# A change to a kernel

A Trainium2 kernel in Tile for eight cores. Each change is traced through the code before it is run; then its result is given, and at the end why.

## The inputs

From the reference program:

~~~python
kernel_name = 'mk_adaln_d1_jaxref_r8_32950c'
~~~

The reference program's inputs, by name, type and shape, before any split over the cores:

~~~text
L0_attn_x: bfloat16 [8, 512, 128]
L0_attn_w_q: bfloat16 [8, 8, 16]
L0_attn_w_k: bfloat16 [8, 8, 16]
L0_attn_w_v: bfloat16 [8, 8, 16]
L0_ffn_gate_w: bfloat16 [128, 32]
L0_ffn_shared_gate_w: bfloat16 [128, 256]
L0_ffn_shared_up_w: bfloat16 [128, 256]
L0_ffn_shared_down_w: bfloat16 [256, 128]
L0_ffn_routed_gate_w: bfloat16 [32, 128, 256]
L0_ffn_routed_up_w: bfloat16 [32, 128, 256]
L0_ffn_routed_down_w: bfloat16 [32, 256, 128]
L0_c: bfloat16 [8, 128]
L0_wmod: bfloat16 [128, 768]
~~~

## The kernel

This version passes the check below.

~~~python
import ml_dtypes
import numpy as np
from concourse import bass, mybir
F32 = mybir.dt.float32
BF16 = mybir.dt.bfloat16
F16 = mybir.dt.float16
ALU = mybir.AluOpType
ACT = mybir.ActivationFunctionType
AX = mybir.AxisListType
GROUPS = [list(range(8))]
T, D, E, FF, NT = 512, 128, 32, 256, 4
C = 32
NG = E * C // 128
ALL = ("core_a", "core_b", "hbm")
def input_shard_spec():
    return {"L0_attn_x": (ALL, None, None), "L0_c": (ALL, None)}
def _tables():
    half = D // 2
    inv = (1.0 / 10000.0 ** (np.arange(half, dtype=np.float32) / np.float32(half))).astype(np.float32)
    ang = np.arange(T, dtype=np.float32)[:, None] * inv[None, :]
    cos, sin = np.cos(ang), np.sin(ang)
    cosT = np.repeat(cos.T, 2, axis=0)
    sinT = np.repeat(sin.T, 2, axis=0).copy()
    sinT[0::2] *= -1.0
    rope = np.stack([cosT, sinT], axis=1).astype(np.float32)
    i = np.arange(128)
    ident = np.eye(128, dtype=np.float32)
    mask = np.where(i[None, :] > i[:, None], -1e30, 0.0).astype(np.float32)
    tri = (i[:, None] < i[None, :]).astype(np.float32)
    ones = np.ones((128, 128), np.float32)
    blk = (i[:, None] % 16 == i[None, :] % 16).astype(np.float32)
    e32 = np.broadcast_to(np.tile(np.arange(E) * C, NT)[None, :], (128, NT * E))
    bfc = np.stack([ident, mask, tri, ones, blk, e32], axis=1).astype(ml_dtypes.bfloat16)
    f16c = np.concatenate([np.broadcast_to(np.arange(E * C)[None, :], (128, E * C)), ident], axis=1).astype(np.float16)
    f32c = np.concatenate(
        [ident, i[:, None] + 128.0 * np.arange(NG)[None, :], np.broadcast_to(32.0 - np.arange(E), (128, E)), np.full((128, 4), -0.5)],
        axis=1,
    ).astype(np.float32)
    return rope, bfc, f16c, f32c
def kernel(tc, ins, outs):
    nc = tc.nc
    V, A, P, S, G = nc.vector, nc.scalar, nc.tensor, nc.sync, nc.gpsimd
    x, c = ins["L0_attn_x"], ins["L0_c"]
    out = outs[0]
    rope_np, bfc_np, f16c_np, f32c_np = _tables()
    rope_d = nc.inline_tensor(rope_np, name="rope_tab")
    bfc_d = nc.inline_tensor(bfc_np, name="bf_tab")
    f16c_d = nc.inline_tensor(f16c_np, name="f16_tab")
    f32c_d = nc.inline_tensor(f32c_np, name="f32_tab")
    with (
        tc.sbuf_pool(name="const", bufs=1) as K,
        tc.sbuf_pool(name="work", bufs=4) as W,
        tc.psum_pool(name="ps", bufs=1) as PS,
    ):
        x_sb = K.tile([128, NT, D], BF16, name="x_sb")
        S.dma_start(out=x_sb[:], in_=x[0].rearrange("(i p) d -> p i d", p=128))
        c_col = K.tile([128, 1], BF16, name="c_col")
        with nc.allow_non_contiguous_dma("column"):
            A.dma_start(out=c_col[:], in_=c[:, :].rearrange("o d -> d o"))
        wmod = K.tile([128, 6 * D], BF16, name="wmod")
        A.dma_start(out=wmod[:], in_=ins["L0_wmod"][:, :])
        f32c = K.tile([128, 128 + NG + E + 4], F32, name="f32c")
        S.dma_start(out=f32c[:], in_=f32c_d[:, :])
        bfc = K.tile([128, 6, 128], BF16, name="bfc")
        S.dma_start(out=bfc[:], in_=bfc_d[:, :, :])
        wraw = K.tile([128, 3, 128], BF16, name="wraw")
        for n, nm in enumerate("qkv"):
            w = ins["L0_attn_w_" + nm]
            src = w[:, :, :].rearrange("q d h -> q (d h)").unsqueeze(1).broadcast_to([8, 16, 128])
            for q in range(8):
                eng = S if (q + n) % 2 else A
                eng.dma_start(out=wraw[16 * q : 16 * q + 16, n, :], in_=src[q])
        rope = K.tile([128, 2, T], F32, name="rope")
        S.dma_start(out=rope[:], in_=rope_d[:, :, :])
        gatew = K.tile([128, E], BF16, name="gatew")
        S.dma_start(out=gatew[:], in_=ins["L0_ffn_gate_w"][:, :])
        f16c = K.tile([128, E * C + 128], F16, name="f16c")
        S.dma_start(out=f16c[:], in_=f16c_d[:, :])
        sgu = K.tile([128, 2, FF], BF16, name="sgu")
        S.dma_start(out=sgu[:, 0, :], in_=ins["L0_ffn_shared_gate_w"][:, :])
        S.dma_start(out=sgu[:, 1, :], in_=ins["L0_ffn_shared_up_w"][:, :])
        sdn = K.tile([128, 2, D], BF16, name="sdn")
        S.dma_start(out=sdn[:], in_=ins["L0_ffn_shared_down_w"][:, :].rearrange("(j p) d -> p j d", p=128))
        wgu, wdn = [], []
        for g in range(NG):
            gu = K.tile([128, 4, 2, FF], BF16, name=f"wgu{g}")
            dn = K.tile([128, 4, 2, D], BF16, name=f"wdn{g}")
            es = slice(4 * g, 4 * g + 4)
            S.dma_start(out=gu[:, :, 0, :], in_=ins["L0_ffn_routed_gate_w"][es].rearrange("e h f -> h e f"))
            S.dma_start(out=gu[:, :, 1, :], in_=ins["L0_ffn_routed_up_w"][es].rearrange("e h f -> h e f"))
            S.dma_start(out=dn[:], in_=ins["L0_ffn_routed_down_w"][es].rearrange("e (p j) d -> p e j d", j=2))
            wgu.append(gu)
            wdn.append(dn)
        identf = f32c[:, 0:128]
        iotac = f32c[:, 128 : 128 + NG]
        revio = f32c[:, 128 + NG : 128 + NG + E]
        mhalf = f32c[:, 128 + NG + E : 128 + NG + E + 4]
        identb, maskb, tri, ones, blk, e32 = (bfc[:, i, :] for i in range(6))
        iota_s = f16c[:, 0 : E * C]
        ident16 = f16c[:, E * C :]
        th = K.tile([128, 1], F32, name="th")
        A.activation(th[:], c_col[:], ACT.Tanh, scale=0.5)
        sc2 = K.tile([128, 1], F32, name="sc2")
        V.scalar_tensor_tensor(sc2[:], th[:], 1.0, c_col[:], ALU.add, ALU.mult)
        schl = K.tile([128, 2], BF16, name="schl")
        V.tensor_scalar(schl[:, 0:1], sc2[:], 0.5, None, ALU.mult)
        V.scalar_tensor_tensor(schl[:, 1:2], sc2[:], 0.5, schl[:, 0:1], ALU.mult, ALU.subtract)
        mcol_ps = PS.tile([128, 6], F32, name="mcol_ps", tag="sm", bufs=2)
        for i in range(6):
            for h in range(2):
                P.matmul(mcol_ps[:, i : i + 1], wmod[:, 128 * i : 128 * i + 128], schl[:, h : h + 1], start=(h == 0), stop=(h == 1))
        mcol = K.tile([128, 6], F32, name="mcol")
        V.tensor_copy(mcol[:], mcol_ps[:])
        V.tensor_scalar(mcol[:, 1:2], mcol_ps[:, 1:2], 1.0, None, ALU.add)
        V.tensor_scalar(mcol[:, 4:5], mcol_ps[:, 4:5], 1.0, None, ALU.add)
        scb = K.tile([128, 2, 128], BF16, name="scb")
        V.tensor_copy(scb[:], schl[:].unsqueeze(2).broadcast_to([128, 2, 128]))
        mrow_ps = PS.tile([128, 512], F32, name="mrow_ps", tag="big", bufs=4)
        for h in range(2):
            P.matmul(mrow_ps[:], scb[:, h, :], wmod[:, 256:768], start=(h == 0), stop=(h == 1))
        mrow = K.tile([128, 4, 128], F32, name="mrow")
        A.copy(mrow[:], mrow_ps[:].rearrange("p (a d) -> p a d", a=4))
        V.tensor_scalar(mrow[:, 2, :], mrow[:, 2, :], 1.0, None, ALU.add)
        for gi in (0, 3):
            sg = W.tile([128, 128], F32, name="sg")
            V.tensor_scalar(sg[:], mrow[:, gi, :], 0.0, 2.0, ALU.is_ge, ALU.mult)
            ab = W.tile([128, 128], F32, name="ab")
            A.activation(ab[:], mrow[:, gi, :], ACT.Abs)
            V.tensor_scalar(ab[:], ab[:], 0.25, None, ALU.max)
            V.scalar_tensor_tensor(mrow[:, gi, :], sg[:], -1.0, ab[:], ALU.add, ALU.mult)
        ga_r, sb_r, cb1_r, gb_r = (mrow[:, i, :] for i in range(4))
        wf = K.tile([128, 5, 128], F32, name="wf")
        for n, dst, sw in ((0, 0, 1), (1, 2, 3)):
            G.tensor_tensor(wf[:, dst, :], wraw[:, n, :], blk, ALU.mult)
            wv = wf[:, sw, :].rearrange("p (i two) -> p i two", two=2)
            rv = wf[:, dst, :].rearrange("p (i two) -> p i two", two=2)
            G.tensor_copy(wv[:, :, 0:1], rv[:, :, 1:2])
            G.tensor_copy(wv[:, :, 1:2], rv[:, :, 0:1])
        G.tensor_tensor(wf[:, 4, :], wraw[:, 2, :], blk, ALU.mult)
        G.tensor_tensor(wf[:, 4, :], wf[:, 4, :], ga_r, ALU.mult)
        sdng = K.tile([128, 2, D], BF16, name="sdng")
        G.tensor_tensor(sdng[:], sdn[:], gb_r.unsqueeze(1).broadcast_to([128, 2, 128]), ALU.mult)
        def norm(src, i, mv, rstd):
            st = W.tile([128, 6], F32, name="st")
            V.bn_stats(st[:], src)
            V.bn_aggr(mv[:, i, :], st[:])
            ve = W.tile([128, 1], F32, name="ve")
            V.tensor_scalar(ve[:], mv[:, i, 1:2], 1e-5, None, ALU.add)
            G.tensor_tensor(rstd[:, i : i + 1], ve[:], mhalf[:, 0:1], ALU.pow)
            xn = W.tile([128, D], F32, name="xn")
            V.tensor_scalar(xn[:], src, mv[:, i, 0:1], rstd[:, i : i + 1], ALU.subtract, ALU.mult)
            return xn
        mv1 = K.tile([128, NT, 2], F32, name="mv1")
        rs1 = K.tile([128, NT], F32, name="rs1")
        qT, kT, v_sb = [], [], []
        for i in range(NT):
            xn = norm(x_sb[:, i, :], i, mv1, rs1)
            tp = PS.tile([128, 128], F32, name="tp", tag="sm", bufs=2)
            P.transpose(tp[:], xn[:], identf)
            hT = W.tile([128, 128], F32, name="hT")
            A.activation(hT[:], tp[:], ACT.Identity, bias=mcol[:, 0:1], scale=mcol[:, 1:2])
            pj = PS.tile([128, 4, 128], F32, name="pj", tag="big", bufs=4)
            for m in range(4):
                P.matmul(pj[:, m, :], wf[:, m, :], hT[:], start=True, stop=True)
            vp = PS.tile([128, 128], F32, name="vp", tag="sm", bufs=2)
            P.matmul(vp[:], hT[:], wf[:, 4, :], start=True, stop=True)
            vt = K.tile([128, 128], F32, name=f"v{i}")
            A.copy(vt[:], vp[:])
            v_sb.append(vt)
            ts = slice(128 * i, 128 * i + 128)
            pv = pj[:].rearrange("p (a b) t -> p a b t", b=2)
            t1 = W.tile([128, 2, 128], F32, name="t1")
            V.tensor_tensor(t1[:], pv[:, :, 0, :], rope[:, 0:1, ts].broadcast_to([128, 2, 128]), ALU.mult)
            t2 = W.tile([128, 2, 128], F32, name="t2")
            V.tensor_tensor(t2[:], pv[:, :, 1, :], rope[:, 1:2, ts].broadcast_to([128, 2, 128]), ALU.mult)
            qt = K.tile([128, 128], F32, name=f"q{i}")
            kt = K.tile([128, 128], F32, name=f"k{i}")
            G.tensor_tensor(qt[:], t1[:, 0, :], t2[:, 0, :], ALU.add)
            G.tensor_tensor(kt[:], t1[:, 1, :], t2[:, 1, :], ALU.add)
            qT.append(qt)
            kT.append(kt)
        gamma = 1.0 / float(np.sqrt(np.float32(D)))
        mv2 = K.tile([128, NT, 2], F32, name="mv2")
        rs2 = K.tile([128, NT], F32, name="rs2")
        x1 = K.tile([128, NT, D], F32, name="x1")
        h2 = K.tile([128, NT, D], BF16, name="h2")
        hTb = K.tile([128, NT, 128], BF16, name="hTb")
        lg_ps = PS.tile([128, NT, E], F32, name="lg_ps", tag="acc", bufs=1)
        for i in range(NT):
            sp = PS.tile([128, (i + 1) * 128], F32, name="sp", tag="big", bufs=4)
            for j in range(i + 1):
                P.matmul(sp[:, 128 * j : 128 * j + 128], qT[i][:], kT[j][:], start=True, stop=(j < i))
            P.matmul(sp[:, 128 * i : 128 * i + 128], identb, maskb, start=False, stop=True)
            mx = W.tile([128, 1], F32, name="mx")
            V.reduce_max(mx[:], sp[:], axis=AX.X)
            nm = W.tile([128, 1], F32, name="nm")
            V.tensor_scalar(nm[:], mx[:], -gamma, None, ALU.mult)
            pe = W.tile([128, 512], F32, name="pe")
            l = W.tile([128, 1], F32, name="l")
            A.activation(pe[:, : (i + 1) * 128], sp[:], ACT.Exp, bias=nm[:], scale=gamma, accum_out=l[:])
            pt_ps = PS.tile([128, (i + 1) * 128], F32, name="pt_ps", tag="big", bufs=4)
            for j in range(i + 1):
                P.transpose(pt_ps[:, 128 * j : 128 * j + 128], pe[:, 128 * j : 128 * j + 128], identf)
            pT = W.tile([128, 512], F32, name="pT")
            V.tensor_copy(pT[:, : (i + 1) * 128], pt_ps[:])
            y_ps = PS.tile([128, 128], F32, name="y_ps", tag="sm", bufs=2)
            for j in range(i + 1):
                P.matmul(y_ps[:], pT[:, 128 * j : 128 * j + 128], v_sb[j][:], start=(j == 0), stop=(j == i))
            rl = W.tile([128, 1], F32, name="rl")
            V.reciprocal(rl[:], l[:])
            V.scalar_tensor_tensor(x1[:, i, :], y_ps[:], rl[:], x_sb[:, i, :], ALU.mult, ALU.add)
            xn = norm(x1[:, i, :], i, mv2, rs2)
            ht = W.tile([128, D], F32, name="ht")
            G.tensor_tensor(ht[:], xn[:], cb1_r, ALU.mult)
            G.tensor_tensor(h2[:, i, :], ht[:], sb_r, ALU.add)
            tp = PS.tile([128, 128], F32, name="tp", tag="sm", bufs=2)
            P.transpose(tp[:], xn[:], identf)
            hf = W.tile([128, 128], F32, name="hf")
            A.activation(hf[:], tp[:], ACT.Identity, bias=mcol[:, 3:4], scale=mcol[:, 4:5])
            V.tensor_copy(hTb[:, i, :], hf[:])
            hlo = W.tile([128, 128], BF16, name="hlo")
            V.tensor_tensor(hlo[:], hf[:], hTb[:, i, :], ALU.subtract)
            P.matmul(lg_ps[:, i, :], hTb[:, i, :], gatew[:], start=True, stop=False)
            P.matmul(lg_ps[:, i, :], hlo[:], gatew[:], start=False, stop=True)
        lmax = K.tile([128, NT], F32, name="lmax")
        V.tensor_reduce(lmax[:], lg_ps[:], AX.X, ALU.max)
        eq = K.tile([128, NT, E], F32, name="eq")
        V.tensor_tensor(eq[:], lg_ps[:], lmax[:].unsqueeze(2).broadcast_to([128, NT, E]), ALU.is_equal)
        rv3 = revio.unsqueeze(1).broadcast_to([128, NT, E])
        V.tensor_tensor(eq[:], eq[:], rv3, ALU.mult)
        fi = K.tile([128, NT], F32, name="fi")
        V.tensor_reduce(fi[:], eq[:], AX.X, ALU.max)
        oh = K.tile([128, NT, E], BF16, name="oh")
        V.tensor_tensor(oh[:], rv3, fi[:].unsqueeze(2).broadcast_to([128, NT, E]), ALU.is_equal)
        score = K.tile([128, NT], F32, name="score")
        A.activation(score[:], lmax[:], ACT.Tanh, scale=0.5)
        V.tensor_scalar(score[:], score[:], 1.0, 0.5, ALU.add, ALU.mult)
        cum = PS.tile([128, NT, E], F32, name="cum", tag="sm", bufs=2)
        cumf = cum[:].rearrange("p i e -> p (i e)")
        P.matmul(cumf, identb, e32, start=True, stop=False)
        P.matmul(cumf, tri, oh[:].rearrange("p i e -> p (i e)"), start=False, stop=False)
        for j in range(NT - 1):
            n = NT - 1 - j
            P.matmul(cum[:, j + 1 :, :], ones, oh[:, j : j + 1, :].broadcast_to([128, n, E]), start=False, stop=(j == NT - 2))
        sl = K.tile([128, NT, E], F32, name="sl")
        V.tensor_tensor(sl[:], cum[:], oh[:], ALU.mult)
        slot = K.tile([128, NT], F32, name="slot")
        V.tensor_reduce(slot[:], sl[:], AX.X, ALU.add)
        xs_ps = [PS.tile([128, 512], F32, name=f"xs_ps{h}", tag="big", bufs=4) for h in range(2)]
        for i in range(NT):
            pg = W.tile([128, E * C], BF16, name="pg")
            V.tensor_scalar(pg[:], iota_s, slot[:, i : i + 1], score[:, i : i + 1], ALU.is_equal, ALU.mult)
            for h in range(2):
                P.matmul(xs_ps[h][:], h2[:, i, :], pg[:, 512 * h : 512 * h + 512], start=(i == 0), stop=(i == NT - 1))
        xsT = K.tile([128, E * C], BF16, name="xsT")
        V.tensor_copy(xsT[:, 0:512], xs_ps[0][:])
        A.copy(xsT[:, 512:1024], xs_ps[1][:])
        srow = PS.tile([128, NT, 128], F32, name="srow", tag="big", bufs=4)
        for i in range(NT):
            dg = W.tile([128, 128], F16, name="dg")
            V.tensor_scalar(dg[:], ident16, slot[:, i : i + 1], None, ALU.mult)
            ones16 = W.tile([128, 128], F16, name="ones16")
            G.memset(ones16[:], 1.0)
            P.matmul(srow[:, i, :], ones16[:], dg[:], start=True, stop=True)
        srow_sb = K.tile([128, T], F16, name="srow_sb")
        A.copy(srow_sb[:], srow[:].rearrange("p i t -> p (i t)"))
        acc = PS.tile([128, NT, 128], F32, name="acc_ps", tag="acc", bufs=1)
        accf = acc[:].rearrange("p i d -> p (i d)")
        zero = K.tile([1, 512], BF16, name="zero")
        G.memset(zero[:], 0.0)
        P.matmul(accf, zero[:, 0:128], zero[:], start=True, stop=False, skip_group_check=True)
        hTf = hTb[:].rearrange("p i t -> p (i t)")
        for j in range(2):
            gp = PS.tile([128, T], F32, name="gp", tag="big", bufs=4)
            up = PS.tile([128, T], F32, name="up", tag="big", bufs=4)
            P.matmul(gp[:], sgu[:, 0, 128 * j : 128 * j + 128], hTf, start=True, stop=True)
            P.matmul(up[:], sgu[:, 1, 128 * j : 128 * j + 128], hTf, start=True, stop=True)
            sg = W.tile([128, T], BF16, name="sgl")
            A.activation(sg[:], gp[:], ACT.Silu)
            at = W.tile([128, T], BF16, name="at")
            V.tensor_tensor(at[:], up[:], sg[:], ALU.mult)
            for i in range(NT):
                P.matmul(acc[:, i, :], at[:, 128 * i : 128 * i + 128], sdng[:, j, :], start=False, stop=False, skip_group_check=True)
        for g in range(NG):
            gu = PS.tile([128, 2, FF], F32, name="gu", tag="big", bufs=4)
            for j in range(4):
                P.matmul(gu[32 * j : 32 * j + 32, :, :], xsT[:, 128 * g + 32 * j : 128 * g + 32 * j + 32], wgu[g][:, j, :, :], start=True, stop=True)
            sg = W.tile([128, FF], BF16, name="sgr")
            A.activation(sg[:], gu[:, 0, :], ACT.Silu)
            av = W.tile([128, FF], BF16, name="av")
            V.tensor_tensor(av[:], gu[:, 1, :], sg[:], ALU.mult)
            tpb = PS.tile([128, 2, 128], BF16, name="tpb", tag="sm", bufs=2)
            avv = av[:].rearrange("p (f j) -> p f j", j=2)
            for j in range(2):
                P.transpose(tpb[:, j, :], avv[:, :, j], identb)
            aT = W.tile([128, 2, 128], BF16, name="aT")
            A.copy(aT[:], tpb[:])
            dp = PS.tile([128, D], F32, name="dp", tag="sm", bufs=2)
            for j in range(4):
                for f in range(2):
                    P.matmul(dp[32 * j : 32 * j + 32, :], aT[:, f, 32 * j : 32 * j + 32], wdn[g][:, j, f, :], start=(f == 0), stop=(f == 1))
            og = W.tile([128, D], BF16, name="og")
            V.tensor_tensor(og[:], dp[:], gb_r, ALU.mult)
            ptg = W.tile([128, T], BF16, name="ptg")
            V.tensor_scalar(ptg[:], srow_sb[:], iotac[:, g : g + 1], None, ALU.is_equal)
            for i in range(NT):
                P.matmul(acc[:, i, :], ptg[:, 128 * i : 128 * i + 128], og[:], start=False, stop=(g == NG - 1), skip_group_check=True)
        mine = K.tile([128, NT * D], BF16, name="mine")
        V.tensor_tensor(mine[:], accf, x1[:].rearrange("p i d -> p (i d)"), ALU.add)
        every = K.tile([128, 8, NT * D], BF16, name="every")
        with tc.collective(replica_groups=GROUPS, shared_outs=[every[:]], sems=1) as cc:
            (recv,) = cc.sems
            inc = cc.remote_dma_broadcast_einops(every[:], mine[:], remote_sem=recv, repeat="R p f -> S p R f")
            cc.wait_inc(recv, inc, acquire=[every[:]])
        S.dma_start(
            out=out[:, :, :].rearrange("r (i p) d -> p r i d", p=128),
            in_=every[:].rearrange("p r (i d) -> p r i d", i=NT),
        )
~~~

## The check

Each version is built for the chip and then run in the instruction-level simulator with its race detector on. The run must end, and the outputs must be finite and agree with the reference within bounds. A version can fail by a data race, a semaphore race, a deadlock, NaN or inf, wrong values, a read of memory that it has not written, or a refusal by the build. The simulator fills memory that was never written with NaN and refuses most reads of bytes that still belong to an earlier tile. Tile gives a tile its slot at its first write; tiles of one tag take their slots in the order in which the code first writes them, while other ready work may be reordered; a deadlock over slots is found when the kernel is built.

## Change 1, to the kernel above

~~~diff
--- before.py
+++ after.py
@@ -10,10 +10,21 @@
 GROUPS = [list(range(8))]
 T, D, E, FF, NT = 512, 128, 32, 256, 4
 C = 32
+CS = C + 1
+OFF = 2048
 NG = E * C // 128
 ALL = ("core_a", "core_b", "hbm")
+ORDER = (1, 3, 2, 0)
 def input_shard_spec():
     return {"L0_attn_x": (ALL, None, None), "L0_c": (ALL, None)}
+def _pack(parts):
+    cols, spans, at = [], {}, 0
+    for name, a in parts:
+        raw = np.ascontiguousarray(a).view(np.uint16).reshape(128, -1)
+        spans[name] = (at, at + raw.shape[1])
+        at += raw.shape[1]
+        cols.append(raw)
+    return np.concatenate(cols, axis=1).view(ml_dtypes.bfloat16), spans
 def _tables():
     half = D // 2
     inv = (1.0 / 10000.0 ** (np.arange(half, dtype=np.float32) / np.float32(half))).astype(np.float32)
@@ -22,60 +33,73 @@
     cosT = np.repeat(cos.T, 2, axis=0)
     sinT = np.repeat(sin.T, 2, axis=0).copy()
     sinT[0::2] *= -1.0
-    rope = np.stack([cosT, sinT], axis=1).astype(np.float32)
+    rope = np.stack([cosT, sinT], axis=1).astype(np.float32) * np.float32(float(D) ** -0.25)
+    rope = rope.reshape(128, 2, 2, 256).transpose(2, 0, 1, 3).copy()
     i = np.arange(128)
+    bf = ml_dtypes.bfloat16
     ident = np.eye(128, dtype=np.float32)
-    mask = np.where(i[None, :] > i[:, None], -1e30, 0.0).astype(np.float32)
-    tri = (i[:, None] < i[None, :]).astype(np.float32)
-    ones = np.ones((128, 128), np.float32)
-    blk = (i[:, None] % 16 == i[None, :] % 16).astype(np.float32)
-    e32 = np.broadcast_to(np.tile(np.arange(E) * C, NT)[None, :], (128, NT * E))
-    bfc = np.stack([ident, mask, tri, ones, blk, e32], axis=1).astype(ml_dtypes.bfloat16)
-    f16c = np.concatenate([np.broadcast_to(np.arange(E * C)[None, :], (128, E * C)), ident], axis=1).astype(np.float16)
-    f32c = np.concatenate(
-        [ident, i[:, None] + 128.0 * np.arange(NG)[None, :], np.broadcast_to(32.0 - np.arange(E), (128, E)), np.full((128, 4), -0.5)],
-        axis=1,
-    ).astype(np.float32)
-    return rope, bfc, f16c, f32c
+    sel = np.zeros((128, 128), np.float32)
+    sel[:8] = i[None, :] // 16 == np.arange(8)[:, None]
+    a = _pack(
+        [
+            ("identf", ident),
+            ("identb", ident.astype(bf)),
+            ("ident16", ident.astype(np.float16)),
+            ("blk", (i[:, None] % 16 == i[None, :] % 16).astype(bf)),
+            ("sel", sel.astype(bf)),
+            ("mhalf", np.full((128, 4), -0.5, np.float32)),
+        ]
+    )
+    es = np.arange(E)
+    slots = (es[:, None] * CS + np.arange(C)[None, :]).reshape(-1) - OFF
+    b = _pack(
+        [
+            ("mask", np.where(i[None, :] > i[:, None], -1e30, 0.0).astype(bf)),
+            ("tri", (i[:, None] < i[None, :]).astype(bf)),
+            ("ones", np.ones((128, 128), bf)),
+            ("cen", (ident - 1.0 / 128.0).astype(np.float32)),
+            ("e33", np.broadcast_to((es * CS).astype(np.float32), (128, E)).copy()),
+            ("iotac", slots.reshape(NG, 128).T.astype(np.float32).copy()),
+            ("iotas", np.broadcast_to(slots.astype(np.float16), (128, E * C)).copy()),
+            ("ones16", np.ones((128, 128), np.float16)),
+        ]
+    )
+    return rope, a, b
 def kernel(tc, ins, outs):
     nc = tc.nc
     V, A, P, S, G = nc.vector, nc.scalar, nc.tensor, nc.sync, nc.gpsimd
     x, c = ins["L0_attn_x"], ins["L0_c"]
     out = outs[0]
-    rope_np, bfc_np, f16c_np, f32c_np = _tables()
+    rope_np, (ca_np, ca_s), (cb_np, cb_s) = _tables()
     rope_d = nc.inline_tensor(rope_np, name="rope_tab")
-    bfc_d = nc.inline_tensor(bfc_np, name="bf_tab")
-    f16c_d = nc.inline_tensor(f16c_np, name="f16_tab")
-    f32c_d = nc.inline_tensor(f32c_np, name="f32_tab")
+    ca_d = nc.inline_tensor(ca_np, name="ca_tab")
+    cb_d = nc.inline_tensor(cb_np, name="cb_tab")
     with (
         tc.sbuf_pool(name="const", bufs=1) as K,
         tc.sbuf_pool(name="work", bufs=4) as W,
         tc.psum_pool(name="ps", bufs=1) as PS,
     ):
+        big = lambda shape, dt, name: PS.tile(shape, dt, name=name, tag="big", bufs=3)
+        sm = lambda shape, dt, name: PS.tile(shape, dt, name=name, tag="sm", bufs=2)
         x_sb = K.tile([128, NT, D], BF16, name="x_sb")
         S.dma_start(out=x_sb[:], in_=x[0].rearrange("(i p) d -> p i d", p=128))
         c_col = K.tile([128, 1], BF16, name="c_col")
         with nc.allow_non_contiguous_dma("column"):
             A.dma_start(out=c_col[:], in_=c[:, :].rearrange("o d -> d o"))
+        cat = K.tile([128, ca_np.shape[1]], BF16, name="cat")
+        S.dma_start(out=cat[:], in_=ca_d[:, :])
+        wsm = K.tile([8, 3, 128], BF16, name="wsm")
+        for n, nm in enumerate("qkv"):
+            A.dma_start(out=wsm[:, n, :], in_=ins["L0_attn_w_" + nm][:, :, :].rearrange("q d h -> q (d h)"))
         wmod = K.tile([128, 6 * D], BF16, name="wmod")
-        A.dma_start(out=wmod[:], in_=ins["L0_wmod"][:, :])
-        f32c = K.tile([128, 128 + NG + E + 4], F32, name="f32c")
-        S.dma_start(out=f32c[:], in_=f32c_d[:, :])
-        bfc = K.tile([128, 6, 128], BF16, name="bfc")
-        S.dma_start(out=bfc[:], in_=bfc_d[:, :, :])
-        wraw = K.tile([128, 3, 128], BF16, name="wraw")
-        for n, nm in enumerate("qkv"):
-            w = ins["L0_attn_w_" + nm]
-            src = w[:, :, :].rearrange("q d h -> q (d h)").unsqueeze(1).broadcast_to([8, 16, 128])
-            for q in range(8):
-                eng = S if (q + n) % 2 else A
-                eng.dma_start(out=wraw[16 * q : 16 * q + 16, n, :], in_=src[q])
-        rope = K.tile([128, 2, T], F32, name="rope")
-        S.dma_start(out=rope[:], in_=rope_d[:, :, :])
+        S.dma_start(out=wmod[:], in_=ins["L0_wmod"][:, :])
+        rope = K.tile([128, 2, 2, 256], F32, name="rope")
+        for h in range(2):
+            S.dma_start(out=rope[:, h, :, :], in_=rope_d[h])
+        cbt = K.tile([128, cb_np.shape[1]], BF16, name="cbt")
+        S.dma_start(out=cbt[:], in_=cb_d[:, :])
         gatew = K.tile([128, E], BF16, name="gatew")
         S.dma_start(out=gatew[:], in_=ins["L0_ffn_gate_w"][:, :])
-        f16c = K.tile([128, E * C + 128], F16, name="f16c")
-        S.dma_start(out=f16c[:], in_=f16c_d[:, :])
         sgu = K.tile([128, 2, FF], BF16, name="sgu")
         S.dma_start(out=sgu[:, 0, :], in_=ins["L0_ffn_shared_gate_w"][:, :])
         S.dma_start(out=sgu[:, 1, :], in_=ins["L0_ffn_shared_up_w"][:, :])
@@ -91,13 +115,16 @@
             S.dma_start(out=dn[:], in_=ins["L0_ffn_routed_down_w"][es].rearrange("e (p j) d -> p e j d", j=2))
             wgu.append(gu)
             wdn.append(dn)
-        identf = f32c[:, 0:128]
-        iotac = f32c[:, 128 : 128 + NG]
-        revio = f32c[:, 128 + NG : 128 + NG + E]
-        mhalf = f32c[:, 128 + NG + E : 128 + NG + E + 4]
-        identb, maskb, tri, ones, blk, e32 = (bfc[:, i, :] for i in range(6))
-        iota_s = f16c[:, 0 : E * C]
-        ident16 = f16c[:, E * C :]
+        def view(t, spans, name, dt=BF16):
+            lo, hi = spans[name]
+            ap = t[:, lo:hi]
+            return ap if dt == BF16 else ap.bitcast(dt)
+        identf, identb, ident16 = view(cat, ca_s, "identf", F32), view(cat, ca_s, "identb"), view(cat, ca_s, "ident16", F16)
+        blk, sel, mhalf = view(cat, ca_s, "blk"), view(cat, ca_s, "sel"), view(cat, ca_s, "mhalf", F32)
+        maskb, tri, ones = view(cbt, cb_s, "mask"), view(cbt, cb_s, "tri"), view(cbt, cb_s, "ones")
+        cen, e33, iotac = view(cbt, cb_s, "cen", F32), view(cbt, cb_s, "e33", F32), view(cbt, cb_s, "iotac", F32)
+        iota_s, ones16 = view(cbt, cb_s, "iotas", F16), view(cbt, cb_s, "ones16", F16)
+        A.preload_act_table(ACT.Exp)
         th = K.tile([128, 1], F32, name="th")
         A.activation(th[:], c_col[:], ACT.Tanh, scale=0.5)
         sc2 = K.tile([128, 1], F32, name="sc2")
@@ -105,163 +132,199 @@
         schl = K.tile([128, 2], BF16, name="schl")
         V.tensor_scalar(schl[:, 0:1], sc2[:], 0.5, None, ALU.mult)
         V.scalar_tensor_tensor(schl[:, 1:2], sc2[:], 0.5, schl[:, 0:1], ALU.mult, ALU.subtract)
-        mcol_ps = PS.tile([128, 6], F32, name="mcol_ps", tag="sm", bufs=2)
+        mcol_ps = sm([128, 6], F32, "mcol_ps")
         for i in range(6):
             for h in range(2):
                 P.matmul(mcol_ps[:, i : i + 1], wmod[:, 128 * i : 128 * i + 128], schl[:, h : h + 1], start=(h == 0), stop=(h == 1))
         mcol = K.tile([128, 6], F32, name="mcol")
         V.tensor_copy(mcol[:], mcol_ps[:])
-        V.tensor_scalar(mcol[:, 1:2], mcol_ps[:, 1:2], 1.0, None, ALU.add)
-        V.tensor_scalar(mcol[:, 4:5], mcol_ps[:, 4:5], 1.0, None, ALU.add)
+        mc3 = mcol[:].rearrange("p (a b) -> p a b", a=2)[:, :, 1:2]
+        V.tensor_scalar(mc3, mc3, 1.0, None, ALU.add)
+        wx_ps = big([128, 3, 128], F32, "wx_ps")
+        P.matmul(wx_ps[:], sel[0:8, :], wsm[:], start=True, stop=True)
+        wb = K.tile([128, 5, 128], BF16, name="wb")
+        wqk = wb[:, 0:4, :].rearrange("p (n s) c -> p n s c", s=2)
+        V.tensor_tensor(wqk[:, :, 0, :], wx_ps[:, 0:2, :], blk.unsqueeze(1).broadcast_to([128, 2, 128]), ALU.mult)
+        src = wqk[:, :, 0, :].rearrange("p n (i two) -> p n i two", two=2)
+        dst = wqk[:, :, 1, :].rearrange("p n (i two) -> p n i two", two=2)
+        for s in range(2):
+            G.tensor_copy(dst[:, :, :, s : s + 1], src[:, :, :, 1 - s : 2 - s])
+        V.tensor_tensor(wb[:, 4, :], wx_ps[:, 2, :], blk, ALU.mult)
         scb = K.tile([128, 2, 128], BF16, name="scb")
-        V.tensor_copy(scb[:], schl[:].unsqueeze(2).broadcast_to([128, 2, 128]))
-        mrow_ps = PS.tile([128, 512], F32, name="mrow_ps", tag="big", bufs=4)
+        G.tensor_copy(scb[:], schl[:].unsqueeze(2).broadcast_to([128, 2, 128]))
+        mrow_ps = big([128, 512], F32, "mrow_ps")
         for h in range(2):
             P.matmul(mrow_ps[:], scb[:, h, :], wmod[:, 256:768], start=(h == 0), stop=(h == 1))
         mrow = K.tile([128, 4, 128], F32, name="mrow")
         A.copy(mrow[:], mrow_ps[:].rearrange("p (a d) -> p a d", a=4))
-        V.tensor_scalar(mrow[:, 2, :], mrow[:, 2, :], 1.0, None, ALU.add)
-        for gi in (0, 3):
-            sg = W.tile([128, 128], F32, name="sg")
-            V.tensor_scalar(sg[:], mrow[:, gi, :], 0.0, 2.0, ALU.is_ge, ALU.mult)
-            ab = W.tile([128, 128], F32, name="ab")
-            A.activation(ab[:], mrow[:, gi, :], ACT.Abs)
-            V.tensor_scalar(ab[:], ab[:], 0.25, None, ALU.max)
-            V.scalar_tensor_tensor(mrow[:, gi, :], sg[:], -1.0, ab[:], ALU.add, ALU.mult)
-        ga_r, sb_r, cb1_r, gb_r = (mrow[:, i, :] for i in range(4))
-        wf = K.tile([128, 5, 128], F32, name="wf")
-        for n, dst, sw in ((0, 0, 1), (1, 2, 3)):
-            G.tensor_tensor(wf[:, dst, :], wraw[:, n, :], blk, ALU.mult)
-            wv = wf[:, sw, :].rearrange("p (i two) -> p i two", two=2)
-            rv = wf[:, dst, :].rearrange("p (i two) -> p i two", two=2)
-            G.tensor_copy(wv[:, :, 0:1], rv[:, :, 1:2])
-            G.tensor_copy(wv[:, :, 1:2], rv[:, :, 0:1])
-        G.tensor_tensor(wf[:, 4, :], wraw[:, 2, :], blk, ALU.mult)
-        G.tensor_tensor(wf[:, 4, :], wf[:, 4, :], ga_r, ALU.mult)
-        sdng = K.tile([128, 2, D], BF16, name="sdng")
-        G.tensor_tensor(sdng[:], sdn[:], gb_r.unsqueeze(1).broadcast_to([128, 2, 128]), ALU.mult)
-        def norm(src, i, mv, rstd):
+        clamp = K.tile([128, 2, 128], F32, name="clamp")
+        mg = mrow[:, 0:4:3, :]
+        sgn = K.tile([128, 2, 128], F32, name="sgn")
+        V.tensor_scalar(sgn[:], mg, 0.0, 2.0, ALU.is_ge, ALU.mult)
+        ab = K.tile([128, 2, 128], F32, name="ab")
+        V.scalar_tensor_tensor(ab[:], mg, -1.0, mg, ALU.mult, ALU.max)
+        V.tensor_scalar(ab[:], ab[:], 0.25, None, ALU.max)
+        V.scalar_tensor_tensor(clamp[:], sgn[:], -1.0, ab[:], ALU.add, ALU.mult)
+        ga_r, gb_r = clamp[:, 0, :], clamp[:, 1, :]
+        sb_r, cb_r = mrow[:, 1, :], mrow[:, 2, :]
+        G.tensor_scalar(cb_r, cb_r, 1.0, None, ALU.add)
+        def stats(src, i, mv, ve):
             st = W.tile([128, 6], F32, name="st")
             V.bn_stats(st[:], src)
             V.bn_aggr(mv[:, i, :], st[:])
-            ve = W.tile([128, 1], F32, name="ve")
-            V.tensor_scalar(ve[:], mv[:, i, 1:2], 1e-5, None, ALU.add)
-            G.tensor_tensor(rstd[:, i : i + 1], ve[:], mhalf[:, 0:1], ALU.pow)
-            xn = W.tile([128, D], F32, name="xn")
-            V.tensor_scalar(xn[:], src, mv[:, i, 0:1], rstd[:, i : i + 1], ALU.subtract, ALU.mult)
-            return xn
+            V.tensor_scalar(ve[:, i : i + 1], mv[:, i, 1:2], 1e-5, None, ALU.add)
         mv1 = K.tile([128, NT, 2], F32, name="mv1")
+        ve1 = K.tile([128, NT], F32, name="ve1")
         rs1 = K.tile([128, NT], F32, name="rs1")
-        qT, kT, v_sb = [], [], []
-        for i in range(NT):
-            xn = norm(x_sb[:, i, :], i, mv1, rs1)
-            tp = PS.tile([128, 128], F32, name="tp", tag="sm", bufs=2)
-            P.transpose(tp[:], xn[:], identf)
-            hT = W.tile([128, 128], F32, name="hT")
+        qT, kT, vhi, vlo = [], [], [], []
+        for h in range(2):
+            for i in (2 * h, 2 * h + 1):
+                stats(x_sb[:, i, :], i, mv1, ve1)
+            hs = slice(2 * h, 2 * h + 2)
+            G.tensor_tensor(rs1[:, hs], ve1[:, hs], mhalf[:, 0:2], ALU.pow)
+            tp = sm([128, 256], F32, "tp")
+            for k in range(2):
+                i = 2 * h + k
+                xn = W.tile([128, D], F32, name="xn")
+                V.tensor_scalar(xn[:], x_sb[:, i, :], mv1[:, i, 0:1], rs1[:, i : i + 1], ALU.subtract, ALU.mult)
+                P.transpose(tp[:, 128 * k : 128 * k + 128], xn[:], identf)
+            hT = W.tile([128, 256], F32, name="hT")
             A.activation(hT[:], tp[:], ACT.Identity, bias=mcol[:, 0:1], scale=mcol[:, 1:2])
-            pj = PS.tile([128, 4, 128], F32, name="pj", tag="big", bufs=4)
-            for m in range(4):
-                P.matmul(pj[:, m, :], wf[:, m, :], hT[:], start=True, stop=True)
-            vp = PS.tile([128, 128], F32, name="vp", tag="sm", bufs=2)
-            P.matmul(vp[:], hT[:], wf[:, 4, :], start=True, stop=True)
-            vt = K.tile([128, 128], F32, name=f"v{i}")
-            A.copy(vt[:], vp[:])
-            v_sb.append(vt)
+            hh = W.tile([128, 256], BF16, name="hh")
+            V.tensor_copy(hh[:], hT[:])
+            hl = W.tile([128, 256], BF16, name="hl")
+            V.tensor_tensor(hl[:], hT[:], hh[:], ALU.subtract)
+            for n, lst in ((0, qT), (1, kT)):
+                pj = big([128, 2, 256], F32, "pj")
+                for s in range(2):
+                    P.matmul(pj[:, s, :], wb[:, 2 * n + s, :], hh[:], start=True, stop=False)
+                    P.matmul(pj[:, s, :], wb[:, 2 * n + s, :], hl[:], start=False, stop=True)
+                t1 = W.tile([128, 2, 256], F32, name="t1")
+                V.tensor_tensor(t1[:], pj[:], rope[:, h, :, :], ALU.mult)
+                qt = K.tile([128, 256], F32, name=f"qk{n}{h}")
+                G.tensor_tensor(qt[:], t1[:, 0, :], t1[:, 1, :], ALU.add)
+                lst.append(qt)
+            for k in range(2):
+                i = 2 * h + k
+                ts = slice(128 * k, 128 * k + 128)
+                vp = sm([128, 128], F32, "vp")
+                P.matmul(vp[:], hh[:, ts], wb[:, 4, :], start=True, stop=False)
+                P.matmul(vp[:], hl[:, ts], wb[:, 4, :], start=False, stop=True)
+                v32 = W.tile([128, 128], F32, name="v32")
+                V.tensor_tensor(v32[:], vp[:], ga_r, ALU.mult)
+                vh = K.tile([128, 129], F16, name=f"vh{i}")
+                G.memset(vh[:, 128:129], 1.0)
+                A.copy(vh[:, 0:128], v32[:])
+                vl = K.tile([128, 128], F16, name=f"vl{i}")
+                G.tensor_tensor(vl[:], v32[:], vh[:, 0:128], ALU.subtract)
+                vhi.append(vh)
+                vlo.append(vl)
+        g1 = K.tile([128, E], F32, name="g1")
+        V.tensor_scalar(g1[:], gatew[:], mcol[:, 4:5], None, ALU.mult)
+        g2_ps = sm([128, E], F32, "g2_ps")
+        P.matmul(g2_ps[:], cen, g1[:], start=True, stop=True)
+        ghl = K.tile([128, 2, E], BF16, name="ghl")
+        V.tensor_copy(ghl[:, 0, :], g2_ps[:])
+        V.tensor_tensor(ghl[:, 1, :], g2_ps[:], ghl[:, 0, :], ALU.subtract)
+        sbb = K.tile([128, 2, 128], BF16, name="sbb")
+        sb_b = mcol[:, 3:4].broadcast_to([128, 128])
+        V.tensor_copy(sbb[:, 0, :], sb_b)
+        V.tensor_tensor(sbb[:, 1, :], sb_b, sbb[:, 0, :], ALU.subtract)
+        g0_ps = sm([128, E], F32, "g0_ps")
+        for h in range(2):
+            P.matmul(g0_ps[:], sbb[:, h, :], gatew[:], start=(h == 0), stop=(h == 1))
+        g0 = K.tile([128, E], F32, name="g0")
+        V.tensor_copy(g0[:], g0_ps[:])
+        sdng = K.tile([128, 2, D], BF16, name="sdng")
+        G.tensor_tensor(sdng[:], sdn[:], gb_r.unsqueeze(1).broadcast_to([128, 2, 128]), ALU.mult)
+        mv2 = K.tile([128, NT, 2], F32, name="mv2")
+        ve2 = K.tile([128, NT], F32, name="ve2")
+        rs2 = K.tile([128, NT], F32, name="rs2")
+        x1hl = K.tile([128, 2, T], BF16, name="x1hl")
+        h2 = K.tile([128, NT, D], BF16, name="h2")
+        slot = K.tile([128, NT], F32, name="slot")
+        score = K.tile([128, NT], F32, name="score")
+        oh = K.tile([128, NT, E], BF16, name="oh")
+        lgc = PS.tile([128, NT, 2, E], F32, name="lgc", tag="acc", bufs=1)
+        xs_ps = [PS.tile([128, 512], F32, name=f"xs_ps{h}", tag=f"xs{h}", bufs=1) for h in range(2)]
+        exps = []
+        for at, i in enumerate(ORDER):
+            n = i + 1
+            q = qT[i // 2][:, 128 * (i % 2) : 128 * (i % 2) + 128]
+            sp = big([128, n * 128], F32, "sp")
+            for j in range(0, n, 2):
+                w = min(2, n - j) * 128
+                last = j + 2 >= n
+                P.matmul(sp[:, 128 * j : 128 * j + w], q, kT[j // 2][:, 0:w], start=True, stop=not last)
+            P.matmul(sp[:, 128 * i : 128 * n], identb, maskb, start=False, stop=True)
+            nm = W.tile([128, 1], F32, name="nm")
+            V.reduce_max(nm[:], sp[:], axis=AX.X, negate=True)
+            pe = W.tile([128, n * 128], F16, name="pe", tag="pe", padded_shape=[128, 512])
+            exps.append(A.activation(pe[:], sp[:], ACT.Exp, bias=nm[:]))
+            pt_ps = big([128, n * 128], F16, "pt_ps")
+            for j in range(n):
+                P.transpose(pt_ps[:, 128 * j : 128 * j + 128], pe[:, 128 * j : 128 * j + 128], ident16)
+            pT = W.tile([128, n * 128], F16, name="pT", tag="pT", padded_shape=[128, 512])
+            cut = 128 * ((n + 1) // 2)
+            V.tensor_copy(pT[:, 0:cut], pt_ps[:, 0:cut])
+            if n > 1:
+                A.copy(pT[:, cut:], pt_ps[:, cut:])
+            y = sm([128, 129], F32, "y")
+            for j in range(n):
+                P.matmul(y[:], pT[:, 128 * j : 128 * j + 128], vhi[j][:], start=(j == 0), stop=False)
+                P.matmul(y[:, 0:128], pT[:, 128 * j : 128 * j + 128], vlo[j][:], start=False, stop=(j == n - 1))
+            rl = W.tile([128, 1], F32, name="rl")
+            V.reciprocal(rl[:], y[:, 128:129])
+            x1 = W.tile([128, D], F32, name="x1")
+            V.scalar_tensor_tensor(x1[:], y[:, 0:128], rl[:], x_sb[:, i, :], ALU.mult, ALU.add)
+            stats(x1[:], i, mv2, ve2)
+            G.tensor_tensor(rs2[:, i : i + 1], ve2[:, i : i + 1], mhalf[:, 0:1], ALU.pow)
+            tp2 = sm([128, 128], F32, "tp2")
+            P.transpose(tp2[:], x1[:], identf)
             ts = slice(128 * i, 128 * i + 128)
-            pv = pj[:].rearrange("p (a b) t -> p a b t", b=2)
-            t1 = W.tile([128, 2, 128], F32, name="t1")
-            V.tensor_tensor(t1[:], pv[:, :, 0, :], rope[:, 0:1, ts].broadcast_to([128, 2, 128]), ALU.mult)
-            t2 = W.tile([128, 2, 128], F32, name="t2")
-            V.tensor_tensor(t2[:], pv[:, :, 1, :], rope[:, 1:2, ts].broadcast_to([128, 2, 128]), ALU.mult)
-            qt = K.tile([128, 128], F32, name=f"q{i}")
-            kt = K.tile([128, 128], F32, name=f"k{i}")
-            G.tensor_tensor(qt[:], t1[:, 0, :], t2[:, 0, :], ALU.add)
-            G.tensor_tensor(kt[:], t1[:, 1, :], t2[:, 1, :], ALU.add)
-            qT.append(qt)
-            kT.append(kt)
-        gamma = 1.0 / float(np.sqrt(np.float32(D)))
-        mv2 = K.tile([128, NT, 2], F32, name="mv2")
-        rs2 = K.tile([128, NT], F32, name="rs2")
-        x1 = K.tile([128, NT, D], F32, name="x1")
-        h2 = K.tile([128, NT, D], BF16, name="h2")
-        hTb = K.tile([128, NT, 128], BF16, name="hTb")
-        lg_ps = PS.tile([128, NT, E], F32, name="lg_ps", tag="acc", bufs=1)
-        for i in range(NT):
-            sp = PS.tile([128, (i + 1) * 128], F32, name="sp", tag="big", bufs=4)
-            for j in range(i + 1):
-                P.matmul(sp[:, 128 * j : 128 * j + 128], qT[i][:], kT[j][:], start=True, stop=(j < i))
-            P.matmul(sp[:, 128 * i : 128 * i + 128], identb, maskb, start=False, stop=True)
-            mx = W.tile([128, 1], F32, name="mx")
-            V.reduce_max(mx[:], sp[:], axis=AX.X)
-            nm = W.tile([128, 1], F32, name="nm")
-            V.tensor_scalar(nm[:], mx[:], -gamma, None, ALU.mult)
-            pe = W.tile([128, 512], F32, name="pe")
-            l = W.tile([128, 1], F32, name="l")
-            A.activation(pe[:, : (i + 1) * 128], sp[:], ACT.Exp, bias=nm[:], scale=gamma, accum_out=l[:])
-            pt_ps = PS.tile([128, (i + 1) * 128], F32, name="pt_ps", tag="big", bufs=4)
-            for j in range(i + 1):
-                P.transpose(pt_ps[:, 128 * j : 128 * j + 128], pe[:, 128 * j : 128 * j + 128], identf)
-            pT = W.tile([128, 512], F32, name="pT")
-            V.tensor_copy(pT[:, : (i + 1) * 128], pt_ps[:])
-            y_ps = PS.tile([128, 128], F32, name="y_ps", tag="sm", bufs=2)
-            for j in range(i + 1):
-                P.matmul(y_ps[:], pT[:, 128 * j : 128 * j + 128], v_sb[j][:], start=(j == 0), stop=(j == i))
-            rl = W.tile([128, 1], F32, name="rl")
-            V.reciprocal(rl[:], l[:])
-            V.scalar_tensor_tensor(x1[:, i, :], y_ps[:], rl[:], x_sb[:, i, :], ALU.mult, ALU.add)
-            xn = norm(x1[:, i, :], i, mv2, rs2)
+            A.copy(x1hl[:, 0, ts], tp2[:])
+            V.tensor_tensor(x1hl[:, 1, ts], tp2[:], x1hl[:, 0, ts], ALU.subtract)
+            lg = lgc[:, i, 0, :]
+            P.matmul(lg, x1hl[:, 0, ts], ghl[:, 0, :], start=True, stop=False)
+            P.matmul(lg, x1hl[:, 0, ts], ghl[:, 1, :], start=False, stop=False)
+            P.matmul(lg, x1hl[:, 1, ts], ghl[:, 0, :], start=False, stop=True)
+            lgs = W.tile([128, E], F32, name="lgs")
+            V.scalar_tensor_tensor(lgs[:], lg, rs2[:, i : i + 1], g0[:], ALU.mult, ALU.add)
+            lmax = W.tile([128, 1], F32, name="lmax")
+            V.reduce_max(lmax[:], lgs[:], axis=AX.X)
+            V.tensor_scalar(oh[:, i, :], lgs[:], lmax[:], None, ALU.is_equal)
+            cum = lgc[:, i, 1, :]
+            P.matmul(cum, tri, oh[:, i, :], start=True, stop=(at == 0))
+            for k, j in enumerate(ORDER[:at]):
+                P.matmul(cum, ones, oh[:, j, :], start=False, stop=(k == at - 1))
+            ws = W.tile([128, E], F32, name="ws")
+            V.scalar_tensor_tensor(ws[:], oh[:, i, :], -float(OFF), e33, ALU.mult, ALU.add)
+            us = W.tile([128, E], F32, name="us")
+            V.scalar_tensor_tensor(us[:], cum, float(C), ws[:], ALU.min, ALU.add)
+            V.tensor_reduce(slot[:, i : i + 1], us[:], AX.X, ALU.min)
+            tn = W.tile([128, 1], F32, name="tn")
+            A.activation(tn[:], lmax[:], ACT.Tanh, scale=0.5)
+            G.tensor_scalar(score[:, i : i + 1], tn[:], 1.0, 0.5, ALU.add, ALU.mult)
             ht = W.tile([128, D], F32, name="ht")
-            G.tensor_tensor(ht[:], xn[:], cb1_r, ALU.mult)
-            G.tensor_tensor(h2[:, i, :], ht[:], sb_r, ALU.add)
-            tp = PS.tile([128, 128], F32, name="tp", tag="sm", bufs=2)
-            P.transpose(tp[:], xn[:], identf)
-            hf = W.tile([128, 128], F32, name="hf")
-            A.activation(hf[:], tp[:], ACT.Identity, bias=mcol[:, 3:4], scale=mcol[:, 4:5])
-            V.tensor_copy(hTb[:, i, :], hf[:])
-            hlo = W.tile([128, 128], BF16, name="hlo")
-            V.tensor_tensor(hlo[:], hf[:], hTb[:, i, :], ALU.subtract)
-            P.matmul(lg_ps[:, i, :], hTb[:, i, :], gatew[:], start=True, stop=False)
-            P.matmul(lg_ps[:, i, :], hlo[:], gatew[:], start=False, stop=True)
-        lmax = K.tile([128, NT], F32, name="lmax")
-        V.tensor_reduce(lmax[:], lg_ps[:], AX.X, ALU.max)
-        eq = K.tile([128, NT, E], F32, name="eq")
-        V.tensor_tensor(eq[:], lg_ps[:], lmax[:].unsqueeze(2).broadcast_to([128, NT, E]), ALU.is_equal)
-        rv3 = revio.unsqueeze(1).broadcast_to([128, NT, E])
-        V.tensor_tensor(eq[:], eq[:], rv3, ALU.mult)
-        fi = K.tile([128, NT], F32, name="fi")
-        V.tensor_reduce(fi[:], eq[:], AX.X, ALU.max)
-        oh = K.tile([128, NT, E], BF16, name="oh")
-        V.tensor_tensor(oh[:], rv3, fi[:].unsqueeze(2).broadcast_to([128, NT, E]), ALU.is_equal)
-        score = K.tile([128, NT], F32, name="score")
-        A.activation(score[:], lmax[:], ACT.Tanh, scale=0.5)
-        V.tensor_scalar(score[:], score[:], 1.0, 0.5, ALU.add, ALU.mult)
-        cum = PS.tile([128, NT, E], F32, name="cum", tag="sm", bufs=2)
-        cumf = cum[:].rearrange("p i e -> p (i e)")
-        P.matmul(cumf, identb, e32, start=True, stop=False)
-        P.matmul(cumf, tri, oh[:].rearrange("p i e -> p (i e)"), start=False, stop=False)
-        for j in range(NT - 1):
-            n = NT - 1 - j
-            P.matmul(cum[:, j + 1 :, :], ones, oh[:, j : j + 1, :].broadcast_to([128, n, E]), start=False, stop=(j == NT - 2))
-        sl = K.tile([128, NT, E], F32, name="sl")
-        V.tensor_tensor(sl[:], cum[:], oh[:], ALU.mult)
-        slot = K.tile([128, NT], F32, name="slot")
-        V.tensor_reduce(slot[:], sl[:], AX.X, ALU.add)
-        xs_ps = [PS.tile([128, 512], F32, name=f"xs_ps{h}", tag="big", bufs=4) for h in range(2)]
-        for i in range(NT):
+            G.scalar_tensor_tensor(ht[:], x1[:], mv2[:, i, 0:1], cb_r, ALU.subtract, ALU.mult)
+            G.scalar_tensor_tensor(h2[:, i, :], ht[:], rs2[:, i : i + 1], sb_r, ALU.mult, ALU.add)
             pg = W.tile([128, E * C], BF16, name="pg")
             V.tensor_scalar(pg[:], iota_s, slot[:, i : i + 1], score[:, i : i + 1], ALU.is_equal, ALU.mult)
             for h in range(2):
-                P.matmul(xs_ps[h][:], h2[:, i, :], pg[:, 512 * h : 512 * h + 512], start=(i == 0), stop=(i == NT - 1))
+                P.matmul(xs_ps[h][:], h2[:, i, :], pg[:, 512 * h : 512 * h + 512], start=(at == 0), stop=(at == NT - 1))
+        silu = A.preload_act_table(ACT.Silu)
+        for e in exps:
+            tc.add_manual_dep(
+                silu.ins, e.ins.name, mybir.DependencyInfo(mybir.DependencyClass.NoSync, mybir.DependencyReason.DATA), reason="table after exp"
+            )
         xsT = K.tile([128, E * C], BF16, name="xsT")
         V.tensor_copy(xsT[:, 0:512], xs_ps[0][:])
         A.copy(xsT[:, 512:1024], xs_ps[1][:])
-        srow = PS.tile([128, NT, 128], F32, name="srow", tag="big", bufs=4)
+        srow = big([128, NT, 128], F32, "srow")
         for i in range(NT):
             dg = W.tile([128, 128], F16, name="dg")
             V.tensor_scalar(dg[:], ident16, slot[:, i : i + 1], None, ALU.mult)
-            ones16 = W.tile([128, 128], F16, name="ones16")
-            G.memset(ones16[:], 1.0)
-            P.matmul(srow[:, i, :], ones16[:], dg[:], start=True, stop=True)
+            P.matmul(srow[:, i, :], ones16, dg[:], start=True, stop=True)
         srow_sb = K.tile([128, T], F16, name="srow_sb")
         A.copy(srow_sb[:], srow[:].rearrange("p i t -> p (i t)"))
         acc = PS.tile([128, NT, 128], F32, name="acc_ps", tag="acc", bufs=1)
@@ -269,10 +332,18 @@
         zero = K.tile([1, 512], BF16, name="zero")
         G.memset(zero[:], 0.0)
         P.matmul(accf, zero[:, 0:128], zero[:], start=True, stop=False, skip_group_check=True)
+        for i in range(NT):
+            for k in range(2):
+                P.matmul(acc[:, i, :], x1hl[:, k, i::4], identb, start=False, stop=False, skip_group_check=True)
+        hTb = K.tile([128, NT, 128], BF16, name="hTb")
+        ht_ps = big([128, NT, 128], BF16, "ht_ps")
+        for i in range(NT):
+            P.transpose(ht_ps[:, i, :], h2[:, i, :], identb)
+        V.tensor_copy(hTb[:], ht_ps[:])
         hTf = hTb[:].rearrange("p i t -> p (i t)")
         for j in range(2):
-            gp = PS.tile([128, T], F32, name="gp", tag="big", bufs=4)
-            up = PS.tile([128, T], F32, name="up", tag="big", bufs=4)
+            gp = big([128, T], F32, "gp")
+            up = big([128, T], F32, "up")
             P.matmul(gp[:], sgu[:, 0, 128 * j : 128 * j + 128], hTf, start=True, stop=True)
             P.matmul(up[:], sgu[:, 1, 128 * j : 128 * j + 128], hTf, start=True, stop=True)
             sg = W.tile([128, T], BF16, name="sgl")
@@ -280,22 +351,22 @@
             at = W.tile([128, T], BF16, name="at")
             V.tensor_tensor(at[:], up[:], sg[:], ALU.mult)
             for i in range(NT):
-                P.matmul(acc[:, i, :], at[:, 128 * i : 128 * i + 128], sdng[:, j, :], start=False, stop=False, skip_group_check=True)
+                P.matmul(acc[:, i, :], at[:, i::4], sdng[:, j, :], start=False, stop=False, skip_group_check=True)
         for g in range(NG):
-            gu = PS.tile([128, 2, FF], F32, name="gu", tag="big", bufs=4)
+            gu = big([128, 2, FF], F32, "gu")
             for j in range(4):
                 P.matmul(gu[32 * j : 32 * j + 32, :, :], xsT[:, 128 * g + 32 * j : 128 * g + 32 * j + 32], wgu[g][:, j, :, :], start=True, stop=True)
             sg = W.tile([128, FF], BF16, name="sgr")
             A.activation(sg[:], gu[:, 0, :], ACT.Silu)
             av = W.tile([128, FF], BF16, name="av")
             V.tensor_tensor(av[:], gu[:, 1, :], sg[:], ALU.mult)
-            tpb = PS.tile([128, 2, 128], BF16, name="tpb", tag="sm", bufs=2)
+            tpb = sm([128, 2, 128], BF16, "tpb")
             avv = av[:].rearrange("p (f j) -> p f j", j=2)
             for j in range(2):
                 P.transpose(tpb[:, j, :], avv[:, :, j], identb)
             aT = W.tile([128, 2, 128], BF16, name="aT")
             A.copy(aT[:], tpb[:])
-            dp = PS.tile([128, D], F32, name="dp", tag="sm", bufs=2)
+            dp = sm([128, D], F32, "dp")
             for j in range(4):
                 for f in range(2):
                     P.matmul(dp[32 * j : 32 * j + 32, :], aT[:, f, 32 * j : 32 * j + 32], wdn[g][:, j, f, :], start=(f == 0), stop=(f == 1))
@@ -304,15 +375,16 @@
             ptg = W.tile([128, T], BF16, name="ptg")
             V.tensor_scalar(ptg[:], srow_sb[:], iotac[:, g : g + 1], None, ALU.is_equal)
             for i in range(NT):
-                P.matmul(acc[:, i, :], ptg[:, 128 * i : 128 * i + 128], og[:], start=False, stop=(g == NG - 1), skip_group_check=True)
+                P.matmul(acc[:, i, :], ptg[:, i::4], og[:], start=False, stop=(g == NG - 1), skip_group_check=True)
         mine = K.tile([128, NT * D], BF16, name="mine")
-        V.tensor_tensor(mine[:], accf, x1[:].rearrange("p i d -> p (i d)"), ALU.add)
+        V.tensor_copy(mine[:, 0:256], accf[:, 0:256])
+        A.copy(mine[:, 256:512], accf[:, 256:512])
         every = K.tile([128, 8, NT * D], BF16, name="every")
         with tc.collective(replica_groups=GROUPS, shared_outs=[every[:]], sems=1) as cc:
             (recv,) = cc.sems
             inc = cc.remote_dma_broadcast_einops(every[:], mine[:], remote_sem=recv, repeat="R p f -> S p R f")
             cc.wait_inc(recv, inc, acquire=[every[:]])
         S.dma_start(
-            out=out[:, :, :].rearrange("r (i p) d -> p r i d", p=128),
-            in_=every[:].rearrange("p r (i d) -> p r i d", i=NT),
+            out=out[:, :, :].rearrange("r (p i) d -> p r (i d)", i=NT),
+            in_=every[:],
         )
~~~

### Trace

1. Hunks in order.
- Constants: `CS=33`, `OFF=2048`, `ORDER=(1,3,2,0)`; `_pack` builds two byte-packed tables, `cat` and `cbt`, read through `bitcast` views.
- PSUM tags: "big" goes from 4 to 3 buffers, "sm" stays at 2, "acc" at 1, and new "xs0" and "xs1" have 1 each.
- QKV weights: 24 small DMAs become three into `wsm` plus a matmul with `sel`; `wb` is BF16.
- Gates: `clamp`, `sgn`, `ab` replace the loop.
- Projection works on 256-token halves with hi/lo splits; v becomes F16 hi/lo with a ones column.
- Router is folded into the attention loop: `ghl`, `g0`, `lgc`, new slot numbers.
- Tail: x1 enters `acc` through the PE, `hTb` comes from `h2`, tokens are strided `i::4`, and the output is viewed as `(p i)`.

2. PSUM total: 3 + 2 + 1 + 1 + 1 = 8 banks, exactly the eight the Trainium skill's PSUM page gives. The widest tiles, `[128,512]` F32 and `pj` `[128,2,256]` F32, are 2048 B. `lgc` is 4·2·32·4 = 1024 B, and `pt_ps` and `ht_ps` at 2-byte dtypes reach 1024 B. Every tile fits one bank.

3. Do the packed views start on aligned bytes? In `cat`, in 2-byte columns: identf 0–256, identb 256–384, ident16 384–512, blk 512–640, sel 640–768, mhalf 768–776. In `cbt`: mask, tri and ones to 384; cen 384–640; e33 640–704; iotac 704–720; iotas 720–1744; ones16 to 1872. All F32 starts are even columns, so 4-byte aligned. One DMA per table writes all of it before any view is read.

4. Weight expansion: `wx_ps[m] = sum_q sel[q,m]*wsm[q]`, and `sel[q,m]` is 1 where m//16 = q. Row m receives row m//16 of `wsm`, as the sixteen-fold broadcast gave. Operands start at partition 0 with 8 rows. The blk mask and the pair swap `1 - s : 2 - s` reproduce `wf` slots 0 to 3. The product with blk is exact in BF16.

5. Rope: reshape to [p,cs,h,t] and transpose to [h,p,cs,t] matches `rope[:, h, :, :]` against `pj[:, s, :]`. Each of q and k carries D^-0.25, so scores carry D^-0.5; dropping `scale=gamma` from Exp is balanced.

6. `pj` holds two accumulation groups in one bank. Could `wb[2n+1] @ hh` with start=True issue before the hl matmul of s=0, which waits for `V.tensor_tensor(hl...)`? That start would clear the bank's bits and the late hl would overwrite. Both matmuls write the same tile and the same bank. Same-bank accesses inside one tensor are tracked, and two TensorE instructions there get queue order, the order the code traces. The skill's TensorE page says matmuls start and complete in program order. So s=0 closes before s=1 starts.

7. The same question for `lgc`: lg's third matmul waits for `x1hl[:, 1, ts]`, and cum of another tile opens with start=True in that bank. With ORDER (1,3,2,0) the traced order is lg(1), cum(1), lg(3), cum(3), and so on to cum(0). The step 6 ordering applies, since `lgc` is one tensor. A start clears bits, not data, so finished lg and cum values survive until V reads them.

8. `sp`: for i=1, one start over columns 0–256, then the mask on 128–256. For i=3, start on 0–256, start on 256–512, mask on 384–512 whose bits are set. For i=2, widths 256 and 128, mask on 256–384. For i=0, 128 and 128. Each mask adds onto set bits.

9. `y`: the first matmul writes 129 columns; `vlo` adds to 0–128. Column 128 sums the F16 exponentials that also form the numerator, at least 1, so the reciprocal is finite. Its last write precedes the final stop, whose matmul writes only 0–128; V's read is ordered by dependency on all writers. The rounding of `pe` is shared by numerator and denominator.

10. Router algebra: `cen @ g1` equals g1 minus its mean, so x1·g2 = (x1−mean)·g1; multiplying by rs2 and adding `g0` (shift·gate) restores the logits. `mcol` columns 1 and 4 get +1 through the a=2, b=3 view. Only the lo·lo product is dropped, near 2^-16 relative, with a small chance of flipping an argmax.

11. Slots: the chosen expert gives e·33 + min(cum,32) − 2048, in −2048 to −993; the others are at least 0, so `min` picks the chosen one. These integers are exact in F16. `iotas` and `iotac` omit the 33rd position, so an overflowing token matches nothing. Counting in ORDER rather than token order permutes positions inside an expert only; dispatch and gather use the same slot. If no expert passes 32 tokens, the result is unaffected.

12. New operands: GpSimd's `scalar_tensor_tensor`, `tensor_scalar` and `tensor_copy` touch only SBUF. `t1`, `lgs`, `us` and `v32` each have one PSUM input. Transposes keep the input dtype: F32 for `tp` and `tp2`, F16 for `pt_ps`, BF16 for `ht_ps`. V and A both read `pt_ps` and `accf`; two engines on one tensor's bank are serialized.

13. Slot waits: "big" runs wx, mrow, pj×4, then sp and pt alternating, srow, ht, gp, up, gu. "sm" runs y, tp2 per tile; y(3) needs y(1)'s readers, and tp2(1)'s first write comes before its own. `acc` waits for `lgc`, whose last reader is us of i=0, with no dependence on `acc`. Work tags have four slots; `x1` and `ht` have exactly four tiles. No cycle appears. The manual dependency links table loads with the Exps, and neither direction closes a cycle.

14. Tail: `x1hl[:, k, i::4]` as lhsT against identb puts token 4p+i on partition p. `at` and `ptg` use the same stride, and the output `(p i)` with merged `(i d)` agrees. The zero matmul set all bits, so every start=False adds.

15. Forecast: the riskiest access is the shared `lgc` bank, where an early start would turn logits into their low part; the order in step 6 closes it. Residual risk lies in argument acceptance by the builder and in rounding at the argmax. A pass is expected.

Verdict before the run: it passes the check (chance of passing: 76 in 100).

### Result

The version was refused by the build.

~~~text
ValueError: I-413: Engine Pool is invalid for TensorScalarPtr instruction. Must be DVE. A scalar_tensor_tensor runs only on the Vector engine (DVE), and the compiler refuses the program. Use nc.vector.scalar_tensor_tensor
~~~

## Trying a fix

The message refuses engine Pool for a TensorScalarPtr instruction and ties it to `scalar_tensor_tensor`, which only the Vector engine may run. `G` is `nc.gpsimd`, so the two added lines `G.scalar_tensor_tensor(ht[:], ...)` and `G.scalar_tensor_tensor(h2[:, i, :], ...)` set it off. The old code used `G.tensor_tensor` for these products. Step 12 checked only that the operands lie in SBUF, which does not make the operation legal on Pool. A repair must keep the fused centring, scaling and shift and issue both on `V`. Splitting them on Pool would need other operations with per-partition scalars. Every other `scalar_tensor_tensor` already uses `V`. The two `G.tensor_scalar` calls take immediates and are a different operation, so they stay.

~~~diff
--- before.py
+++ after.py
@@ -307,6 +307,6 @@
             G.tensor_scalar(score[:, i : i + 1], tn[:], 1.0, 0.5, ALU.add, ALU.mult)
             ht = W.tile([128, D], F32, name="ht")
-            G.scalar_tensor_tensor(ht[:], x1[:], mv2[:, i, 0:1], cb_r, ALU.subtract, ALU.mult)
-            G.scalar_tensor_tensor(h2[:, i, :], ht[:], rs2[:, i : i + 1], sb_r, ALU.mult, ALU.add)
+            V.scalar_tensor_tensor(ht[:], x1[:], mv2[:, i, 0:1], cb_r, ALU.subtract, ALU.mult)
+            V.scalar_tensor_tensor(h2[:, i, :], ht[:], rs2[:, i : i + 1], sb_r, ALU.mult, ALU.add)
             pg = W.tile([128, E * C], BF16, name="pg")
             V.tensor_scalar(pg[:], iota_s, slot[:, i : i + 1], score[:, i : i + 1], ALU.is_equal, ALU.mult)
~~~

Both calls now run on the engine that the message asks for, with the same operands and arithmetic. All operands are in SBUF, start at partition 0 and carry one pointer scalar each. No tile or PSUM bank is added, and Tile orders the new accesses. What remains is what the refusal may have hidden: the two `G.tensor_scalar` calls, the table preloads and their manual dependency, and a rounding flip at the router's argmax. A pass is likelier than not. Chance of passing: 76 in 100.

The patched version passed the check.

The pass confirms that moving both calls to `V` removes the refusal and that the printed `G.tensor_scalar` calls are accepted; the patched version was not run on a chip. The patch cures the fault for the check. It gives up having Pool do this part of `h2`. Another place to mend is before the products: normalize on `V` and keep the kernel's former `G.tensor_tensor` pair. That version was not run. So the try's "A repair must keep the fused centring, scaling and shift and issue both on `V`" is too strict: the message asks only that no `scalar_tensor_tensor` run on Pool.

## Why change 1 failed

The rule that decides the case comes from the build's message: an instruction must be one that its engine accepts, wherever its operands lie. Before the change `V` centred and scaled `x1`, with `rstd` raised to its power by a `G.tensor_tensor`, and `G` multiplied by `cb1_r` and added `sb_r`, also with `tensor_tensor`. Either of the two new fused calls on `G` breaks the rule by itself.

On a chip. The build refuses this version, so no program exists and nothing reaches a chip.

The trace in hindsight. Step 12 went wrong: "GpSimd's `scalar_tensor_tensor`, `tensor_scalar` and `tensor_copy` touch only SBUF." It tested the memory of the operands and took for granted that the engine accepts the instruction. In the printed code, every `scalar_tensor_tensor` of the passing kernel is on `V`, while `G` there carries `tensor_tensor`, `tensor_copy` and `memset`; the two calls on `G` were a new pairing of engine and instruction. That was a warning, not proof. Step 15 left "argument acceptance by the builder" as residual risk without naming these lines.

The patched version passed with the PSUM sharing, slot numbers and strides of steps 2 to 14 unchanged. Steps 6 and 7 rest on "queue order, the order the code traces": Tile gives two TensorE accesses to one PSUM bank of one tensor queue order only. The pass shows that the outputs, which depend on `pj` and `lgc`, came out within bounds.

To carry over. When a change puts a fused instruction on GpSimd, check that the engine accepts that instruction at all, not only that its operands lie in SBUF: `scalar_tensor_tensor` is accepted on the Vector engine only.
